# A change to a kernel

A Trainium2 kernel in raw Bass. Each change is traced through the code before it is run; then its result is given, and at the end why.

## The inputs

From the reference program:

~~~python
kernel_name = 'mk_decoder_postln_d2_seqx_r8_03e50f'
~~~

The reference program's inputs, by name, type and shape:

~~~text
x: float32 [128, 64, 128]
ctx_1024: float32 [128, 64, 128]
mask_Bx1xS2_if1: int32 [128, 1, 64]
L0_attn_Wq: float32 [128, 128]
L0_attn_Wk: float32 [128, 128]
L0_attn_Wv: float32 [256, 128]
L0_attn_Wg: float32 [256, 128]
L0_attn_Wgk1: float32 [32, 128]
L0_attn_Wgk2: float32 [128, 32]
L0_attn_bgk2: float32 [128]
L0_attn_Wout: float32 [128, 256]
L0_attn_rms_w: float32 [64]
L0_xattn_Wq: float32 [128, 128]
L0_xattn_bq: float32 [128]
L0_xattn_Wk: float32 [128, 128]
L0_xattn_bk: float32 [128]
L0_xattn_Wo: float32 [128, 128]
L0_xattn_bo: float32 [128]
L0_ffn_w_gate: float32 [512, 128]
L0_ffn_w_up: float32 [512, 128]
L0_ffn_w_down: float32 [128, 512]
L1_attn_W_attn: float32 [128, 384]
L1_attn_b_attn: float32 [384]
L1_attn_W_proj: float32 [128, 128]
L1_attn_b_proj: float32 [128]
L1_attn_temperature: float32 [1]
L1_xattn_Wq: float32 [128, 128]
L1_xattn_Wk: float32 [128, 128]
L1_xattn_Wv: float32 [128, 128]
L1_xattn_Wo: float32 [128, 128]
L1_ffn_base_w: float32 [128, 128]
L1_ffn_base_b: float32 [128]
L1_ffn_lora_A: float32 [128, 8]
L1_ffn_lora_B: float32 [8, 8, 128]
L1_ffn_router_w: float32 [8, 128]
L1_ffn_router_b: float32 [8]
~~~

## The kernel

This version passes the check below. Parts that the changes do not touch are left out, as marked.

~~~python
from contextlib import ExitStack
import numpy as np
import concourse.bass as bass
from concourse import mybir
SUBLAYERS = 6
NSEQ, SEQ, D = 128, 64, 128
P = 128
TILE = 2 * SEQ
NT = NSEQ * SEQ // TILE
G = 4
NG = NT // G
GW = G * TILE
# ... lines 13 to 15 left out
GH, GDK, GDV = 4, 32, 64
LEVELS = 6
HALF = SEQ // 2
# ... lines 19 to 21 left out
E, R = 8, 8
# ... lines 23 to 84 left out
def back(g, p, t, k, groups=NG):
    over, t = (t - k) // G, (t - k) % G
    g, p = g + over, (p + over) % 2
    if not 0 <= g < groups:
# ... lines 89 to 95 stand in the diff
        for n in range(t * self.parts // G, (t + 1) * self.parts // G):
            self.early(0, 0, n)
    def slot(self, n):
        for half in self.halves:
            half(n // G, n // G % 2, n % G)
DRAINS = 5
def sequence(parts):
    gla, *slotted, mix = parts
    for g in range(-1, NG):
        gla.body(g, g % 2, slotted[0].ahead if g == NG - 1 else lambda t: None)
        for part in parts:
            part.prepare(0, g)
    for i, part in enumerate(slotted):
        before = slotted[i - 1] if i else None
        after = slotted[i + 1] if i + 1 < len(slotted) else mix
        for g in range(part.groups):
            for other in parts:
# ... lines 113 to 122 stand in the diff
                            part.early(g + 1, 1 - g % 2, k)
                if not before and n < DRAINS:
                    gla.drain(n)
                if g + 1 == part.groups:
                    after.ahead(t)
    before = slotted[-1]
    for g in range(-2, NG + 2):
        if g + 2 < before.lag:
            before.slot(before.groups * G + g + 2)
        mix.body(g)
class Counts:
    def __init__(self, sh, nc, tag):
        self.nc, self.tag, self.sems = nc, tag, {}
        sh.counts.append(self)
        self.last, self.base, self.adopted = {}, {}, {}
    def new(self, *names):
        for n in names:
            self.sems[n] = self.nc.alloc_semaphore(name=f"{self.tag}_{n}")
    def adopt(self, other, names):
        for name, (theirs, total) in names.items():
            self.adopted[name], self.base[name] = other.sems[theirs], total
    def wait(self, eng, name, n):
        eng.wait_ge(self[name], self.base.get(name, 0) + n)
# ... lines 146 to 157 left out
    def free_group(self, eng, name, g, per, turn=2):
# ... lines 159 to 166 left out
class Stage:
    def __init__(self, sh, c, loads):
        self.sh, self.c, self.loads, self.programs = sh, c, loads, {}
# ... lines 170 to 174 left out
    def load(self, sp):
        for dst, src in self.loads:
            sp.dma_start(dst, src).then_inc(self.c["weights"], 16)
def tokens(sh, g, t=0, n=G):
# ... lines 179 to 227 left out
def tensor_scores(nc, S, still, spread, start=True, stop=True):
# ... lines 229 to 240 left out
def vector_softmax_in(nc, eng, c, S, mx, pe_in, g, t):
# ... lines 242 to 247 left out
    nc.vector.tensor_tensor(pe_in[:, pp, :].rearrange("q (r j k) -> q r j k", j=QH, k=SEQ), quads(S),
                            m.unsqueeze(3).to_broadcast([P, 4, QH, SEQ]), ALU.subtract).then_inc(c["sub"], 1)
# ... lines 250 to 252 left out
def attention_over_keys(nc, sh, ac, am, prev):
    with ExitStack() as ctx:
# ... lines 255 to 261 left out
        wq, wk, wv, wo = ([kept(f"{n}_{kind}", [P, D]) for kind in ("causal", "masked")] for n in ("wq", "wk", "wv", "wo"))
# ... lines 263 to 290 left out
        S = bank("S", 4)
# ... lines 292 to 297 left out
        loads = [(dst[:, :], x[n]) for i, x in enumerate((ac, am))
# ... lines 299 to 305 left out
        NW = 16 * len(loads)
        PREP, ZEROS = 9, 2 * G
        stage = Stage(sh, c, loads)
        c.last = {**{n: ("sub", 2 * NT) for n in range(4)}, 4: ("v", 4 * NG), 5: ("pT", 4 * NT),
                  6: ("h", 2 * NT), 7: ("h", 2 * NT)}
        stage.normed = lambda eng, g: eng.wait_ge(c["norm"], (g + 1) * G)
        @stage.on("sync")
        def _(sp):
            sp.wait_ge(c["prep"], PREP)
            sh.context_read(sp)
            for n in range(NG):
# ... lines 317 to 319 left out
                sp.dma_start(cT[:, p, :], am["ctx_T"][:, bass.ds(n * GW, GW)]).then_inc(c[f"ctx{p}"], 16)
# ... lines 321 to 326 left out
        def _(pool):
            def prepare(stage_, g):
                if stage_ == 2 and 4 <= g < 4 + 2 * G:
                    nc.gpsimd.memset(vz[:, (g - 4) // G, (g - 4) % G, :, :, :], 0.0).then_inc(c["zeros"], 1)
            def early(g, p, part):
                causal = g < NG
                if g == 0 and part == 0:
                    pool.wait_ge(c["weights"], NW)
# ... lines 335 to 344 left out
            def slot(g, p, t):
                if (n := back(g, p, t, 3, 2 * NG)) and n[2] == G - 1:
                    pool_moments(nc, pool, sh, b, c, n[0], n[1])
            return Part(early, (lambda g, p, t: None, slot), 3, groups=2 * NG, prepare=prepare)
        @stage.on("tensor")
        def _(pe):
            def prepare(stage_, g):
                if stage_ == 0 and g == -1:
                    pe.wait_ge(c["weights"], NW)
# ... lines 354 to 381 left out
            def early(g, p, part):
# ... lines 383 to 393 left out
                if part == 6:
                    c.await_nth(pe, "qT", g, 1, 1)
                    src = b.xT if causal else cT
# ... lines 397 to 466 left out
            def first(g, p, t):
# ... lines 468 to 480 left out
        def _(act):
# ... lines 482 to 490 left out
            def early(g, p, part):
# ... lines 492 to 519 left out
            def first(g, p, t):
# ... lines 521 to 536 left out
        def _(dve):
            def prepare(stage_, g):
# ... lines 539 to 569 left out
            def slot(g, p, t):
                if n := back(g, p, t, 3, 2 * NG):
                    weighted(*n)
                if n := back(g, p, t, 0, 2 * NG):
                    vector_softmax_in(nc, dve, c, S, mx, pe_in, n[0], n[2])
                if n := back(g, p, t, 3, 2 * NG):
                    gg, p2, tt = n
                    if tt == 0 and gg < NG:
                        c.await_nth(dve, "xr", gg, 1, 1)
                    vector_residual(nc, dve, sh, b, c, gg, p2, tt, OB[tt % 2][:, 2 * P:2 * P + D])
            return Part(lambda g, p, part: None, (lambda g, p, t: None, slot), 3, groups=2 * NG, prepare=prepare)
        return stage
def attention_over_queries(nc, sh, a, prev):
    with ExitStack() as ctx:
# ... lines 584 to 591 left out
        wq, wk, wo = (kept(n, [P, D]) for n in ("wq", "wk", "wo"))
# ... lines 593 to 610 left out
        S = bank("S", 4)
        E_ = bank("E")
        OB = bank("O", 2)
        OUT = bank("OUT")
# ... lines 615 to 618 left out
        loads = [(wq[:, :], a["wq"]), (wk[:, :], a["wk"]), (wo[:, :], a["wo"]),
# ... lines 620 to 622 left out
        NW = 16 * len(loads)
        PREP, ZEROS = 2, 1
        SPREADS = (2, 3, 4, 6)
        stage = Stage(sh, c, loads)
        c.last = {**{n: ("exp", NT) for n in range(4)}, 4: ("v", NG), 5: ("oT", NT), 6: ("oT", NT), 7: ("h", NT)}
        stage.normed = lambda eng, g: eng.wait_ge(c["norm"], (g + 1) * G)
# ... lines 629 to 634 left out
        def _(pool):
            def early(g, p, part):
# ... lines 637 to 651 left out
            def scale_values(g, p, t):
# ... lines 653 to 656 left out
                if g == 0 and t == 0:
                    pool.wait_ge(c["zeros"], ZEROS)
                c.free_last(pool, "pv", g, t, 2)
                nc.gpsimd.tensor_tensor(
                    vz[:, pp, :, :].rearrange("q r (j c) -> q (r j) c", c=40)[:, :, 0:HD],
                    vtok[:, p, t, :].rearrange("q (h c) -> q h c", c=HD),
                    rinv[:, pp, :].unsqueeze(2).to_broadcast([P, H, HD]), ALU.mult).then_inc(c["vz"], 1)
            def halve(g, p, t):
                if g == 0 and t == 0:
                    nc.gpsimd.memset(vz[:, :, :, :], 0.0).then_inc(c["zeros"], 1)
# ... lines 667 to 684 left out
        def _(pe):
            def project(w, src, name):
                nc.tensor.matmul(E_[:, :], w[:, :], src, start=True, stop=True).then_inc(c[name], 1)
            def early(g, p, part):
                if g == 0 and part == 0:
                    pe.wait_ge(c["weights"], NW)
# ... lines 691 to 743 left out
            def first(g, p, t):
# ... lines 745 to 753 left out
        def _(act):
            def early(g, p, part):
# ... lines 756 to 776 left out
            def first(g, p, t):
# ... lines 778 to 805 left out
        def _(dve):
            def prepare(stage_, g):
                if stage_ == 0 and g == 6:
                    dve.wait_ge(c["weights"], NW)
                    nc.vector.memset(qscale[:, :], float(-1 / np.sqrt(8.0))).then_inc(c["prep"], 1)
# ... lines 811 to 821 left out
            def slot(g, p, t):
                if n := back(g, p, t, 0):
                    gg, _, tt = n
                    pp = tt % 2
                    c.await_tile(dve, "scores", gg, tt)
                    c.free_last(dve, "direct", gg, tt, 2)
                    m = least[:, pp, :].rearrange("q (r j) -> q r j", j=QH)
                    nc.vector.tensor_reduce(m[:, LEFT:, :], quads(S)[:, LEFT:, :, :], X, ALU.min).then_inc(c["mx"], 1)
                    nc.vector.tensor_reduce(m[:, 0:LEFT, :], quads(S)[:, 0:LEFT, :, :], X, ALU.min).then_inc(c["my"], 1)
                    c.await_tile(dve, "my", gg, tt)
                    c.free_last(dve, "exp", gg, tt, 2)
                    nc.vector.tensor_tensor(pe_in[:, pp, :, :, :], quads(S)[:, 0:LEFT, :, :],
                                            m[:, 0:LEFT, :].unsqueeze(3).to_broadcast([P, LEFT, QH, SEQ]), ALU.subtract) \
                        .then_inc(c["sub"], 1)
                if n := back(g, p, t, 3):
                    gg, p2, tt = n
                    if tt == 0:
                        c.await_nth(dve, "xr", gg, 1, 1)
                    vector_residual(nc, dve, sh, b, c, gg, p2, tt, OUT[:, tt * D:(tt + 1) * D])
                if n := back(g, p, t, 1):
                    invert_sums(*n)
            return Part(lambda g, p, part: None, (lambda g, p, t: None, slot), 3, prepare=prepare)
        return stage
def live(g):
    return 0 <= g < NG
def gated_linear_attention(nc, sh, a):
    with ExitStack() as ctx:
# ... lines 849 to 853 left out
        VW = GH * GDV
        wq, wk = sb("wq", [P, D]), sb("wk", [P, D])
        wvg = sb("wvg", [P, 2 * VW])
        wg1, wg2, wz = sb("wg1", [GDK, D]), sb("wg2", [GDK, D]), sb("wz", [P, D])
        b3, rest1, rest2, part = (sb(n, [3, D]) for n in ("b3", "rest1", "rest2", "part"))
# ... lines 859 to 871 left out
        sh.early_end = nc.sbuf_base
# ... lines 873 to 875 left out
        sq = sb("sq", [P, 2, 2, VW])
        ss = sb("ss", [P, 2, G * GH])
        sse, lns, r0, r1, r2, r3, rs = (sb(n, [P, G * GH]) for n in ("sse", "lns", "r0", "r1", "r2", "r3", "rs"))
        y = sb("y", [P, 2, 2, VW])
        yg = sb("yg", [P, 2, 2, VW])
        yT = sb("yT", [P, 2, 2, VW])
        wout = sb("wout", [P, 2, D])
        rms = sb("rms", [P, 1])
# ... lines 884 to 886 left out
        sh.first_end = nc.sbuf_base
        sh.second_end = sh.first_end + 3 * INNER * 4
        GP = bank("GP", GH)
        E2 = bank("E", 2)
        EA, EB = E2[:, 0:512], E2[:, 512:1024]
# ... lines 892 to 912 stand in the diff
        def halves(ap, level, upper):
            m, n = span(level)
# ... lines 915 to 926 left out
            eng.wait_ge(c[name], g * 2 * per + i * per + n)
        stage = Stage(sh, c, loads)
# ... lines 929 to 934 stand in the diff
            nc.gpsimd.memset(ones[:, :], 1.0).then_inc(c["zeros"], 1)
            pool.wait_ge(c["zeros"], 2)
            nc.gpsimd.memset(low[:, :, :], 0.0).then_inc(c["zeros"], 1)
            nc.gpsimd.memset(qu[:, :, :, SEQ:], 0.0).then_inc(c["zeros"], 1)
            pool.wait_ge(c["zeros"], ZEROS)
            pool.wait_ge(c["weights"], NW)
            def coarse_keys(g, p, i, levels):
# ... lines 942 to 945 left out
                for level in levels:
                    nc.gpsimd.tensor_tensor(
                        halves(low[:, level, i * 256:(i + 1) * 256].rearrange("q (s k) -> q s k", k=SEQ), level, False),
                        nodes(ex[:, seqs, level * SEQ + HALF:(level + 1) * SEQ], level),
                        halves(kT[:, p, i * 256:(i + 1) * 256].rearrange("q (s k) -> q s k", k=SEQ), level, False),
                        ALU.mult).then_inc(c["low"], 1)
            def fine(g, p, i):
                seqs = slice(4 * i, 4 * i + 4)
                level = LEVELS - 2
                nc.gpsimd.tensor_tensor(nodes(up[:, level, seqs, :], level),
                                        nodes(ex[:, seqs, level * SEQ:level * SEQ + HALF], level),
                                        halves(qu[:, p, seqs, 0:SEQ], level, True), ALU.mult).then_inc(c["fine"], 1)
# ... lines 958 to 966 left out
            def gate_products(g, p):
                c.await_nth(pool, "sigmoid", g, 3, 3)
                for i in range(2):
                    nc.gpsimd.tensor_tensor(gate[:, p, 2 * i:2 * i + 2, :], gate[:, p, 2 * i:2 * i + 2, :],
                                            vg[:, p, 2 * i:2 * i + 2, VW:], ALU.mult).then_inc(c["gate"], 1)
# ... lines 972 to 991 left out
            def body(g, p, ahead):
# ... lines 993 to 1012 left out
                if live(g):
# ... lines 1014 to 1017 left out
            def drain(n):
# ... lines 1019 to 1022 left out
                    gated(NG - 1, 1, 1)
                if n == 3:
                    norm_scales(NG - 1, 1)
# ... lines 1026 to 1037 stand in the diff
                if g >= 1:
                    c.await_nth(pe, "ex", g - 1, G, G)
                for t in range(G):
                    last = nc.tensor.transpose(EA[:, t * TILE:(t + 1) * TILE],
                                               tokens(sh, g, t, 1), sh.ident[:, :])
                last.then_inc(c["xT_done"], 1)
            def gate_logits(g, p):
                c.await_nth(pe, "xT", g, 1, 1)
                nc.tensor.matmul(EA[:, :], ones[:, :], bias[:, :, :].rearrange("q t n -> q (t n)"), start=True, stop=False)
                for t in range(G):
                    last = nc.tensor.matmul(EA[:, t * D:(t + 1) * D], b.xT[:, p, t * TILE:(t + 1) * TILE], wz[:, :],
                                            start=False, stop=t == G - 1)
                last.then_inc(c["z_done"], 1)
            def queries(g, p):
                c.await_nth(pe, "xT", g, 1, 1)
                free_pair(pe, "yT", g, 0, 1, 2)
                nc.tensor.matmul(EB[:, :], wq[:, :], b.xT[:, p, :], start=True, stop=True).then_inc(c["q_done"], 1)
            def keys(g, p):
                c.await_nth(pe, "qT", g, 1, 1)
                nc.tensor.matmul(EB[:, :], wk[:, :], b.xT[:, p, :], start=True, stop=True).then_inc(c["k_done"], 1)
            def values_and_gates(g, p, t, bank_):
                nc.tensor.matmul(bank_[:, :], b.xT[:, p, t * TILE:(t + 1) * TILE], wvg[:, :],
# ... lines 1060 to 1119 left out
            def body(g, p, ahead):
                m, n, l, k = live(g), live(g + 1), live(g - 1), live(g - 2)
# ... lines 1122 to 1131 left out
                ahead(0)
                if n:
                    if l:
# ... lines 1135 to 1140 stand in the diff
                    queries(g + 1, 1 - p)
                if m:
                    if n:
# ... lines 1144 to 1193 left out
            def drain(n):
# ... lines 1195 to 1201 left out
                if n == 2:
                    output(NG - 1, 0)
                    output(NG - 1, 1)
# ... lines 1205 to 1210 stand in the diff
            act.wait_ge(c["zeros"], ZEROS)
            def inputs(g, p):
                c.await_nth(act, "xT_done", g, 1, 1)
# ... lines 1214 to 1235 left out
            def gates(g, p, step):
                if step == 0:
                    c.await_nth(act, "vg", g, G, G)
                    c.free_group(act, "yg", g, 2)
                    nc.scalar.activation(gate[:, p, :, :], vg[:, p, :, VW:], ACT.Exp, scale=-1.0).then_inc(c["sigmoid"], 1)
                if step == 1:
                    c.await_nth(act, "sigmoid", g, 1, 3)
                    nc.scalar.activation(gate[:, p, :, :], gate[:, p, :, :], ACT.Ln, bias=1.0).then_inc(c["sigmoid"], 1)
                if step == 2:
                    c.await_nth(act, "sigmoid", g, 2, 3)
                    nc.scalar.activation(gate[:, p, :, :], gate[:, p, :, :], ACT.Exp, scale=-1.0).then_inc(c["sigmoid"], 1)
# ... lines 1247 to 1263 left out
            def outputs(g, p, i):
                await_pair(act, "o_done", g, i, 1, 1)
                if i == 0:
                    c.free_group(act, "y", g, 2)
                nc.scalar.activation(o[:, p, 2 * i:2 * i + 2, :], OB[:, :].rearrange("q (t n) -> q t n", n=VW), ACT.Copy) \
                    .then_inc(c["o"], 1)
# ... lines 1270 to 1283 left out
            def body(g, p, ahead):
# ... lines 1285 to 1338 left out
            def drain(n):
# ... lines 1340 to 1347 left out
                if n == 4:
                    for t in range(G):
                        normalise(NG - 1, 1, t)
# ... lines 1351 to 1363 stand in the diff
            nc.vector.tensor_tensor(rest2[:, :], rest1[:, :], cut1[:, :], ALU.subtract).then_inc(c["split"], 1)
            dve.wait_ge(c["split"], 4)
            nc.vector.tensor_copy(cut2[:, :], rest2[:, :]).then_inc(c["split"], 1)
            nc.vector.tensor_scalar(part[:, :], cut0[:, :], sh.ident[0:3, 0:1], None, ALU.mult).then_inc(c["split"], 1)
            dve.wait_ge(c["split"], 6)
            nc.vector.scalar_tensor_tensor(rest1[:, :], cut1[:, :], sh.ident[0:3, 1:2], part[:, :], ALU.mult, ALU.add) \
                .then_inc(c["split"], 1)
            dve.wait_ge(c["split"], 7)
            nc.vector.scalar_tensor_tensor(b3[:, :], cut2[:, :], sh.ident[0:3, 2:3], rest1[:, :], ALU.mult, ALU.add) \
# ... lines 1373 to 1378 stand in the diff
                c.free_group(dve, "ex_done", g, G)
                nc.vector.scalar_tensor_tensor(g_[:, p, :], EA[:, :], 0.0, zl[:, :], ALU.min, ALU.subtract) \
                    .then_inc(c["g"], 1)
# ... lines 1382 to 1385 left out
            def upper(g, p, i):
# ... lines 1387 to 1390 left out
                for level in range(LEVELS - 2):
                    nc.vector.tensor_tensor(nodes(up[:, level, seqs, :], level),
                                            nodes(ex[:, seqs, level * SEQ:level * SEQ + HALF], level),
                                            halves(qu[:, p, seqs, 0:SEQ], level, True), ALU.mult).then_inc(c["up"], 1)
            def place(g, p, i):
# ... lines 1396 to 1408 left out
                base = (LEVELS - 2) * HALF
# ... lines 1410 to 1422 left out
            def mean_square(g, p):
                c.await_nth(dve, "ss", g, 2, 2)
                c.free_group(dve, "r", g, R, turn=1)
                nc.vector.tensor_scalar(sse[:, :], ss[:, p, :], 1.0 / GDV, LN_EPS, ALU.mult, ALU.add).then_inc(c["r"], 1)
# ... lines 1427 to 1436 left out
            def scaled(g, p, i):
# ... lines 1438 to 1458 left out
            def body(g, p, ahead):
# ... lines 1460 to 1482 left out
            def drain(n):
# ... lines 1484 to 1494 left out
            return Part(body=body, drain=drain)
        return stage
def quantised_ffn(nc, sh, a, prev):
    with ExitStack() as ctx:
# ... lines 1499 to 1515 left out
        ident = kept("ident", [P, P], F16)
# ... lines 1517 to 1525 left out
        sh.ffn_end = nc.sbuf_base
# ... lines 1527 to 1530 left out
        XT, HT = bank("XT", F16), bank("HT", F16)
        OUT = [bank("OUT0"), bank("OUT1")]
# ... lines 1533 to 1537 left out
        loads = [(w[0][:, :], a["w_gate_T"]), (w[1][:, :], a["w_up_T"]),
                 (w[2][:, :].rearrange("q (n d) -> q n d", n=NCH), a["w_down_T"].rearrange("(n q) d -> q n d", q=P))]
        NW = 16 * len(loads)
        def low_half(ap):
            return ap.bitcast(F16).rearrange("q (n two) -> q n two", two=2)[:, :, 0]
        stage = Stage(sh, c, loads)
        c.last = {0: ("hh", NT), 1: ("hh", NT), 2: ("hh", NT), 3: ("hh", NT), 4: ("xqT", NG), 5: ("hqT", NT),
                  6: ("h", NT), 7: ("h", NT)}
        stage.normed = lambda eng, g: eng.wait_ge(c["norm"], g + 1)
        @stage.on("gpsimd")
        def _(pool):
            nc.gpsimd.memset(ones[:, :], 1.0).then_inc(c["ones"], 1)
            nc.gpsimd.memset(back_off[:, :], -HALF_OFFSET).then_inc(c["ones"], 1)
            def early(g, p, part):
# ... lines 1552 to 1593 left out
            def slot(g, p, t):
                if n := back(g, p, t, 1):
                    quantise_inner(*n)
                if (n := back(g, p, t, 3)) and n[2] == G - 1:
                    norm_scales(n[0], n[1])
            return Part(early, (slot,), 3, parts=G)
        @stage.on("tensor")
        def _(pe):
            def prepare(stage_, g):
# ... lines 1603 to 1608 left out
            def early(g, p, part):
# ... lines 1610 to 1620 left out
            def slot(g, p, t):
                if n := back(g, p, t, 2):
                    gg, _, tt = n
                    if gg == 0 and tt == 0:
                        prev.c.freed(pe, 5, 6, 7)
                    c.await_tile(pe, "hr", gg, tt)
                    c.free_last(pe, "hqT", gg, tt, 1)
                    for n_ in range(NCH):
                        last = nc.tensor.transpose(HT[:, n_ * P:(n_ + 1) * P],
                                                   low_half(hr[:, tt % 2, n_ * P:(n_ + 1) * P]), ident[:, :])
                    last.then_inc(c["hqT_done"], 1)
                if n := back(g, p, t, 0):
                    gg, pp, tt = n
                    if gg == 0 and tt == 0:
                        prev.c.freed(pe, 0, 1, 2, 3)
                    c.await_nth(pe, "xqT", gg, 1, 1)
                    c.free_last(pe, "hh", gg, tt, 2)
                    x = xqT[:, pp, tt * TILE:(tt + 1) * TILE]
                    nc.tensor.matmul(GB[tt % 2][:, :], x, wi[0][:, :], start=True, stop=True)
                    nc.tensor.matmul(UB[tt % 2][:, :], x, wi[1][:, :], start=True, stop=True)
                    nc.tensor.matmul(GB[tt % 2][:, :], x, wi[0][:, :], start=True, stop=True).then_inc(c["gu"], 1)
                    nc.tensor.matmul(UB[tt % 2][:, :], x, wi[1][:, :], start=True, stop=True).then_inc(c["gu"], 1)
                if n := back(g, p, t, 2):
                    gg, _, tt = n
                    c.await_tile(pe, "hqT", gg, tt)
                    c.free_last(pe, "h", gg, tt, 2)
                    for n_ in range(NCH):
# ... lines 1648 to 1654 stand in the diff
                if g == 0 and part == 0:
                    act.wait_ge(c["ones"], 2)
                if part == 2:
# ... lines 1658 to 1667 left out
            def slot(g, p, t):
                if n := back(g, p, t, 2):
                    gg, _, tt = n
                    c.await_tile(act, "hqT_done", gg, tt)
                    c.free_last(act, "out_done", gg, tt, 2)
                    nc.scalar.activation(hqT[:, tt % 2, :], HT[:, 0:INNER], ACT.Identity, bias=back_off[:, 0:1]) \
                        .then_inc(c["hqT"], 1)
                if n := back(g, p, t, 0):
                    gg, pp, tt = n
                    if gg == 0 and tt == 0:
                        nc.scalar.preload_act_table_set("silu_and_others")
                    if tt == 0:
                        c.await_nth(act, "gs", gg, 1, 1)
                    c.await_nth(act, "gu", 2 * gg, 2 * tt + 1, G)
                    c.free_last(act, "hh", gg, tt, 2)
                    nc.scalar.activation(sg[:, tt % 2, :], GB[tt % 2][:, :], ACT.Silu,
# ... lines 1684 to 1690 stand in the diff
                if stage_ == 0 and g == -1:
                    dve.wait_ge(c["weights"], NW)
                    for i in range(3):
                        nc.vector.tensor_reduce(wabs[:, i:i + 1], w[i][:, :], X, ALU.add, apply_absolute_value=True) \
                            .then_inc(c["wabs"], 1)
                    nc.vector.tensor_copy(ident[:, :], sh.ident[:, :]).then_inc(c["wprep"], 1)
# ... lines 1697 to 1717 left out
            def early(g, p, part):
# ... lines 1719 to 1769 left out
            def slot(g, p, t):
                cur, out = back(g, p, t, 1), back(g, p, t, 3)
                if cur:
                    gate_up(*cur)
                    largest(*cur)
                if (n := back(g, p, t, 4)) and n[2] == G - 1:
                    shift(n[0], n[1])
                if out:
                    residual(*out)
                    stats(*out)
                if cur:
# ... lines 1781 to 1787 stand in the diff
        b = Shared()
        def sb(name, shape, dt=F32):
            return ctx.enter_context(nc.sbuf_tensor(f"mix_{name}", shape, dt))
# ... lines 1791 to 1794 left out
        W = E + R
# ... lines 1796 to 1800 left out
        weights, small = kept("weights", [P, D]), kept("small", [P, W])
        lora = kept("lora", [P, D])
        b3, rest1, rest2, part = (kept(n, [3, D + E]) for n in ("b3", "rest1", "rest2", "part"))
# ... lines 1804 to 1809 left out
        outer = sb("outer", [P, 2, G, E * R])
# ... lines 1811 to 1813 left out
        XT, OT = bank("XT"), bank("OT")
        OUT = [OUT0, bank("OUT1", 2)]
# ... lines 1816 to 1822 left out
        loads = [(b3[:, 0:D], a["base_b"].rearrange("(a n) -> a n", a=1).to_broadcast([3, D])),
# ... lines 1824 to 1827 left out
        NW = 16 * len(loads)
        stage = Stage(sh, c, loads)
        stage.normed = lambda eng, g: c.wait(eng, "norm", (g + 1) * G)
# ... lines 1831 to 1836 left out
        def _(pool):
            nc.gpsimd.memset(ones[:, :], 1.0).then_inc(c["zeros"], 1)
            nc.gpsimd.memset(small_bias[:, :, :], 0.0).then_inc(c["zeros"], 1)
# ... lines 1840 to 1853 left out
            def body(g):
# ... lines 1855 to 1858 left out
        def _(pe):
            def enter():
                pe.wait_ge(c["weights"], NW)
                pe.wait_ge(c["zeros"], 2)
                pe.wait_ge(c["split"], 10)
                pe.wait_ge(c["scaled"], 1)
                prev.c.freed(pe, 4)
            def turn_x(g):
                prev.normed(pe, NG + g)
                free(pe, "xT", g, 1, 1)
                for t in range(G):
                    last = nc.tensor.transpose(XT[:, t * TILE:(t + 1) * TILE], tokens(sh, g, t, 1), sh.ident[:, :])
                last.then_inc(c["xT_done"], 1)
            def routes(g):
# ... lines 1873 to 1875 left out
                free(pe, "outer", g, 1, 2)
                nc.tensor.matmul(SM[g % 2][:, 0:G * W], ones[:, :], small_bias[:, :, :].rearrange("q t n -> q (t n)"),
                                 start=True, stop=False)
                for t in range(G):
                    last = nc.tensor.matmul(SM[g % 2][:, t * W:(t + 1) * W], xT[:, g % 4, t * TILE:(t + 1) * TILE],
                                            small[:, :], start=False, stop=t == G - 1)
                last.then_inc(c["small"], 1)
            def turn_outer(g, p):
                c.await_nth(pe, "outer", g, 1, 1)
                if g == 0:
# ... lines 1886 to 1896 stand in the diff
                out = OUT[g % 2]
                for i in range(2):
                    nc.tensor.matmul(out[:, i * 512:i * 512 + 2 * D], ones[:, :], bias[:, :, :].rearrange("q t n -> q (t n)"),
                                     start=True, stop=False)
                for t in range(G):
# ... lines 1902 to 1907 stand in the diff
                    last = nc.tensor.matmul(out[:, at:at + D], outerT[rows, p, t // 2, :], lora[rows, :],
# ... lines 1909 to 1920 stand in the diff
        @stage.on("scalar")
        def _(act):
# ... lines 1923 to 1929 left out
            def turned(g, p):
                c.await_nth(act, "outerT_done", g, 1, 1)
                free(act, "out_done", g, 1, 2)
                nc.scalar.activation(outerT[:, p, :, :].rearrange("q i n -> q (i n)"), OT[:, 0:2 * TILE], ACT.Copy) \
# ... lines 1934 to 1939 left out
            def body(g):
# ... lines 1941 to 1950 left out
        def _(dve):
            def prepare(stage_, g):
                if stage_ == 0 and g == 8:
                    dve.wait_ge(c["weights"], NW)
                    nc.vector.tensor_copy(cut0[:, :], b3[:, :]).then_inc(c["split"], 1)
                    nc.vector.tensor_scalar(lora[:, :], lora[:, :], 2.0, None, ALU.mult).then_inc(c["scaled"], 1)
                    dve.wait_ge(c["split"], 1)
                    nc.vector.tensor_tensor(rest1[:, :], b3[:, :], cut0[:, :], ALU.subtract).then_inc(c["split"], 1)
                    dve.wait_ge(c["split"], 2)
                    nc.vector.tensor_copy(cut1[:, :], rest1[:, :]).then_inc(c["split"], 1)
                    dve.wait_ge(c["split"], 3)
                    nc.vector.tensor_tensor(rest2[:, :], rest1[:, :], cut1[:, :], ALU.subtract).then_inc(c["split"], 1)
                    dve.wait_ge(c["split"], 4)
                    nc.vector.tensor_copy(cut2[:, :], rest2[:, :]).then_inc(c["split"], 1)
                    nc.vector.tensor_scalar(part[:, :], cut0[:, :], sh.ident[0:3, 0:1], None, ALU.mult).then_inc(c["split"], 1)
                    dve.wait_ge(c["split"], 6)
                    nc.vector.scalar_tensor_tensor(rest1[:, :], cut1[:, :], sh.ident[0:3, 1:2], part[:, :], ALU.mult, ALU.add) \
                        .then_inc(c["split"], 1)
                    dve.wait_ge(c["split"], 7)
                    nc.vector.scalar_tensor_tensor(b3[:, :], cut2[:, :], sh.ident[0:3, 2:3], rest1[:, :], ALU.mult, ALU.add) \
                        .then_inc(c["split"], 1)
                    dve.wait_ge(c["split"], 8)
                    dve.wait_ge(c["zeros"], 2)
                    nc.vector.tensor_copy(bias[:, :, :], b3[:, 0:D].unsqueeze(1).to_broadcast([3, 2, D])).then_inc(c["split"], 1)
                    nc.vector.tensor_copy(small_bias[:, :, 0:E], b3[:, D:].unsqueeze(1).to_broadcast([3, G, E])) \
                        .then_inc(c["split"], 1)
            def logits(g):
                c.await_nth(dve, "small", g, 1, 1)
                x = logits_of(g)[:, :, 0:E]
                nc.vector.tensor_reduce(mx[:, :], x, X, ALU.max).then_inc(c["mx"], 1)
                c.await_nth(dve, "mx", g, 1, 1)
                nc.vector.tensor_tensor(lg[:, :, :], x, mx[:, :].unsqueeze(2).to_broadcast([P, G, E]), ALU.subtract) \
                    .then_inc(c["lg"], 1)
            def gates(g, p):
                c.await_nth(dve, "ee", g, 1, 1)
                nc.vector.tensor_reduce(esum[:, :], ee[:, :, :], X, ALU.add).then_inc(c["route"], 1)
                c.await_nth(dve, "route", g, 1, 3)
                nc.vector.reciprocal(rm[:, :], esum[:, :]).then_inc(c["route"], 1)
                c.await_nth(dve, "route", g, 2, 3)
                nc.vector.tensor_tensor(gt[:, :, :], ee[:, :, :], rm[:, :].unsqueeze(2).to_broadcast([P, G, E]), ALU.mult) \
                    .then_inc(c["route"], 1)
                c.await_nth(dve, "route", g, 3, 3)
                free(dve, "outerT_done", g, 1, 2)
                nc.vector.tensor_tensor(
                    outer[:, p, :, :].rearrange("q j (e r) -> q j e r", r=R),
                    logits_of(g)[:, :, E:].unsqueeze(2).to_broadcast([P, G, E, R]),
                    gt[:, :, :].unsqueeze(3).to_broadcast([P, G, E, R]), ALU.mult).then_inc(c["outer"], 1)
            def residual(g, p):
                c.await_nth(dve, "out_done", g, 1, 1)
                free(dve, "norm", g, G, 2)
                nc.vector.tensor_tensor(b.h[:, p, :, :].rearrange("q (b a) d -> q a b d", a=2),
                                        OUT[p][:, :].rearrange("q (a n) -> q a n", n=512)[:, :, 0:2 * D]
# ... lines 2003 to 2008 left out
            def moments(g, p):
                c.await_nth(dve, "stats", g, G, G)
                free(dve, "rstd", g, 4, 2)
# ... lines 2012 to 2022 stand in the diff
            return Part(lambda g, p, n: None, parts=G, body=body, prepare=prepare)
        return stage
def decoder(nc, d, out):
    sh = Shared()
    sh.dram, sh.counts = d, []
    with ExitStack() as ctx:
        sh.ctx = ctx
        def kept(name, shape, dt=F32):
            return ctx.enter_context(nc.sbuf_tensor(name, shape, dt, side="right"))
        sh.xs = kept("xs", [P, NT * D])
        sh.ident = kept("ident_sb", [P, P])
        sh.neg_half = kept("neg_half", [P, G])
        sh.cT = kept("context", [P, 2, GW])
        x_in = d["x"].rearrange("(t s) k d -> (s k) t d", s=2)
        x_out = out.rearrange("(t s) k d -> (s k) t d", s=2)
        CHUNKS = 8
        loaded = [nc.alloc_semaphore(name=f"loaded{n}") for n in range(CHUNKS)]
        stored = nc.alloc_semaphore(name="stored")
        sh.consts = nc.alloc_semaphore(name="consts")
        sh.arrived = lambda eng, g: eng.wait_ge(loaded[g * CHUNKS // NG], 16)
# ... lines 2043 to 2045 left out
        gla = gated_linear_attention(nc, sh, of("L0_attn_"))
        cross = attention_over_queries(nc, sh, dict(
            wq=d["L0_xattn_Wq"], wk=d["L0_xattn_Wk"], wo=d["L0_xattn_Wo"],
            bq=d["L0_xattn_bq"], bk=d["L0_xattn_bk"], bo=d["L0_xattn_bo"], ctx_T=d["ctx_T"]), gla)
        ffn = quantised_ffn(nc, sh, of("L0_ffn_"), cross)
        sh.context_read = lambda eng: eng.wait_ge(cross.c["k_done"], NG)
        keys = attention_over_keys(nc, sh, dict(
            wq=w[:, 0:D], wk=w[:, D:2 * D], wv=d["L1_attn_Wv_parity"], wo=d["L1_attn_W_proj"],
            bq=bias[0:D], bk=bias[D:2 * D], bv=bias[2 * D:3 * D], bo=d["L1_attn_b_proj"],
            temperature=d["L1_attn_temperature"]), dict(
            wq=d["L1_xattn_Wq_T"], wk=d["L1_xattn_Wk_T"], wv=d["L1_xattn_Wv_parity"], wo=d["L1_xattn_Wo_T"],
            mask=d["mask_Bx1xS2_if1"], ctx_T=d["ctx_T"]), ffn)
        mix = lora_mixture(nc, sh, of("L1_ffn_"), keys)
        stages = [gla, cross, ffn, keys, mix]
        with nc.Block() as block:
            @block.sync
            def _(sp):
                def load(n):
# ... lines 2064 to 2071 stand in the diff
                    load(n)
                cross.load(sp)
                mix.load(sp)
                cross.programs["sync"](sp)
                keys.programs["sync"](sp)
                for g in range(NG):
                    mix.normed(sp, g)
                    sp.dma_start(x_out[:, g * G:(g + 1) * G, :], tokens(sh, g).rearrange("q (t d) -> q t d", d=D)) \
                        .then_inc(stored, 16)
                sp.wait_ge(stored, NG * 16)
# ... lines 2082 to 2094 left out
        nc.clear_and_free_semaphores([s for c in sh.counts for s in c.sems.values()] + loaded + [stored, sh.consts])
# ... lines 2096 to 2128 left out
~~~

## The check

Each version is built for the chip and then run in the instruction-level simulator with its race detector on. The run must end, and the outputs must be finite and agree with the reference within bounds. A version can fail by a data race, a semaphore race, a deadlock, NaN or inf, wrong values, a read of memory that it has not written, or a refusal by the build. The simulator fills memory that was never written with NaN and refuses most reads of bytes that still belong to an earlier tile. The race detector takes semaphore waits and drains, with what follows from them, as order. Queue order serves between TensorE's matmuls and transposes, except in the row-tile case below; on another engine it does not order a compute instruction's write after an earlier compute instruction's read, whatever the distance. It also counts as data races, when nothing orders them, two engines on one PSUM bank and 32-partition quadrant, reads included; two matmuls from different row tiles of one tiling mode into one bank and quadrant; and two Pool instructions in which different Q7 cores both read or both write the same 16 partitions, the cores being counted from each operand's start partition. A wait on an engine's compute instruction covers its earlier compute instructions. Most reads of SBUF or PSUM bytes last written under another tensor's name are refused, padding included.

## Change 1, to the kernel above

~~~diff
--- before.py
+++ after.py
@@ -89,7 +89,9 @@
         return None
     return g, p, t
 class Part:
-    def __init__(self, early=None, halves=(), lag=0, parts=2 * G, groups=NG, body=None, drain=None, prepare=None):
+    def __init__(self, early=None, halves=(), lag=0, parts=2 * G, groups=NG, body=None, drain=None, prepare=None,
+                 leads=0):
+        self.leads = leads
         self.early, self.halves, self.lag, self.parts = early, halves, lag, parts
         self.groups, self.body, self.drain, self.prepare = groups, body, drain, prepare or (lambda stage, g: None)
     def ahead(self, t):
@@ -113,10 +115,12 @@
                 other.prepare(i + 1, g)
             for t in range(G):
                 n = g * G + t
-                if before and n < before.lag:
+                if before and part.leads <= n < before.lag:
                     before.slot(before.groups * G + n)
                 for h, half in enumerate(part.halves):
                     half(g, g % 2, t)
+                    if before and n < part.leads:
+                        before.slot(before.groups * G + n)
                     if g + 1 < part.groups:
                         for k in range((t * len(part.halves) + h) * part.parts // (G * len(part.halves)),
                                        (t * len(part.halves) + h + 1) * part.parts // (G * len(part.halves))):
@@ -892,21 +896,21 @@
         OB, OUT = bank("OB"), bank("OUT")
         gram_blocks = GP[:, :].rearrange("q (b w) -> q b w", w=256)
         c = Counts(sh, nc, "gla")
-        c.new("weights", "zeros", "split", "scaled", "wz_done", "wz",
+        c.new("first", "weights", "zeros", "split", "scaled", "wz_done", "wz",
               "xT_done", "xT", "z_done", "za", "ze", "zl", "g", "q_done", "qT", "k_done", "kT",
               "vg_done", "vg", "sigmoid", "gate", "ex_done", "ex", "up", "fine", "low", "gram", "cross", "at", "o_done", "o",
               "sq", "ss", "r", "r_ln", "r_exp", "y", "yg", "yT_done", "yT", "out_done", "h", "stats", "moments",
               "rstd", "norm")
         UP, FINE, LOW, AT, R = LEVELS - 2, 2, LEVELS - 1, LEVELS, 5
         ZEROS = 4
-        loads = [(wg1[:, :], a["Wgk1"]), (wg2[:, :], a["Wgk2_T"]),
-                 (b3[:, :], a["bgk2"].rearrange("(a n) -> a n", a=1).to_broadcast([3, D])),
-                 (wq[:, :], a["Wq_T"]), (wk[:, :], a["Wk_T"]), (wvg[:, 0:VW], a["Wv_T"]), (wvg[:, VW:], a["Wg_T"]),
-                 (wout[:, :, :], a["Wout_T"].rearrange("(f q) n -> q f n", f=2)),
-                 (rms[0:GDV, :], a["rms_w"].rearrange("(q a) -> q a", a=1)),
+        b.first_loads = [(b3[:, :], a["bgk2"].rearrange("(a n) -> a n", a=1).to_broadcast([3, D])),
+                         (wg1[:, :], a["Wgk1"]), (wg2[:, :], a["Wgk2_T"])]
+        b.projections = [(wq[:, :], a["Wq_T"]), (wk[:, :], a["Wk_T"]), (wvg[:, 0:VW], a["Wv_T"]),
+                         (wvg[:, VW:], a["Wg_T"]), (wout[:, :, :], a["Wout_T"].rearrange("(f q) n -> q f n", f=2))]
+        loads = [(rms[0:GDV, :], a["rms_w"].rearrange("(q a) -> q a", a=1)),
                  (rms[GDV:P, :], a["rms_w"].rearrange("(q a) -> q a", a=1)),
                  (decay[:, :], sh.dram["decay_sums"]), (node[:, :], sh.dram["node_mask"])]
-        NW = 16 * len(loads)
+        NF, NW = 16 * len(b.first_loads), 16 * (len(loads) + len(b.projections))
         def span(level):
             m = SEQ >> (level + 1)
             return m, HALF // m
@@ -929,6 +933,11 @@
         c.last = {**{n: ("at", 2 * NG * AT) for n in range(GH)}, 4: ("ex", NG * G), 5: ("yT", 2 * NG),
                   6: ("yT", 2 * NG), 7: ("h", 2 * NG)}
         stage.normed = lambda eng, g: eng.wait_ge(c["norm"], (g + 1) * G)
+        stage.loaded = lambda eng: eng.wait_ge(c["weights"], NW)
+        def load_first(sp):
+            for dst, src in b.first_loads:
+                sp.dma_start(dst, src).then_inc(c["first"], 16)
+        stage.load_first = load_first
         @stage.on("gpsimd")
         def _(pool):
             nc.gpsimd.memset(at[:, :, :, :, :], 0.0).then_inc(c["zeros"], 1)
@@ -1026,12 +1035,11 @@
             return Part(body=body, drain=drain)
         @stage.on("tensor")
         def _(pe):
-            pe.wait_ge(c["weights"], NW)
+            pe.wait_ge(c["first"], NF)
             pe.wait_ge(sh.consts, 16)
             nc.tensor.matmul(EA[:, 0:D], wg1[:, :], wg2[:, :], start=True, stop=True).then_inc(c["wz_done"], 1)
             pe.wait_ge(c["zeros"], ZEROS)
             pe.wait_ge(c["split"], 9)
-            pe.wait_ge(c["scaled"], 2)
             pe.wait_ge(c["wz"], 1)
             def turn_x(g, p):
                 sh.arrived(pe, g)
@@ -1135,6 +1143,9 @@
                         await_pair(pe, "o", g - 1, 1, 1, 1)
                     if m:
                         c.await_nth(pe, "vg", g, G, G)
+                    else:
+                        pe.wait_ge(c["weights"], NW)
+                        pe.wait_ge(c["scaled"], 2)
                     values_and_gates(g + 1, 1 - p, 0, OB)
                     if l:
                         await_pair(pe, "yT", g - 1, 0, 1, 1)
@@ -1205,6 +1216,8 @@
             return Part(body=body, drain=drain)
         @stage.on("scalar")
         def _(act):
+            for dst, src in b.projections:
+                act.dma_start(dst, src).then_inc(c["weights"], 16)
             nc.scalar.preload_act_table_set("natural_log_exp_and_others")
             act.wait_ge(c["wz_done"], 1)
             nc.scalar.activation(wz[:, :], EA[:, 0:D], ACT.Copy).then_inc(c["wz"], 1)
@@ -1351,13 +1364,11 @@
             return Part(body=body, drain=drain)
         @stage.on("vector")
         def _(dve):
-            dve.wait_ge(c["weights"], NW)
+            dve.wait_ge(c["first"], NF)
             dve.wait_ge(sh.consts, 16)
             nc.vector.tensor_copy(cut0[:, :], b3[:, :]).then_inc(c["split"], 1)
-            nc.vector.tensor_scalar(wq[:, :], wq[:, :], float(GDK) ** -0.5, None, ALU.mult).then_inc(c["scaled"], 1)
             dve.wait_ge(c["split"], 1)
             nc.vector.tensor_tensor(rest1[:, :], b3[:, :], cut0[:, :], ALU.subtract).then_inc(c["split"], 1)
-            nc.vector.tensor_scalar(wout[:, :, :], wout[:, :, :], rms[:, 0:1], None, ALU.mult).then_inc(c["scaled"], 1)
             dve.wait_ge(c["split"], 2)
             nc.vector.tensor_copy(cut1[:, :], rest1[:, :]).then_inc(c["split"], 1)
             dve.wait_ge(c["split"], 3)
@@ -1373,6 +1384,9 @@
                 .then_inc(c["split"], 1)
             dve.wait_ge(c["split"], 8)
             nc.vector.tensor_copy(bias[:, :, :], b3[:, :].unsqueeze(1).to_broadcast([3, G, D])).then_inc(c["split"], 1)
+            dve.wait_ge(c["weights"], NW)
+            nc.vector.tensor_scalar(wq[:, :], wq[:, :], float(GDK) ** -0.5, None, ALU.mult).then_inc(c["scaled"], 1)
+            nc.vector.tensor_scalar(wout[:, :, :], wout[:, :, :], rms[:, 0:1], None, ALU.mult).then_inc(c["scaled"], 1)
             dve.wait_ge(c["zeros"], ZEROS)
             def log_decay(g, p):
                 c.await_nth(dve, "zl", g, 1, 1)
@@ -1648,7 +1662,7 @@
                         last = nc.tensor.matmul(OUT[tt % 2][:, tt * D:(tt + 1) * D], hqT[:, tt % 2, n_ * P:(n_ + 1) * P],
                                                 wi[2][:, n_ * D:(n_ + 1) * D], start=n_ == 0, stop=n_ == NCH - 1)
                     last.then_inc(c["out_done"], 1)
-            return Part(early, (slot,), 2, parts=G, prepare=prepare)
+            return Part(early, (slot,), 2, parts=G, prepare=prepare, leads=2)
         @stage.on("scalar")
         def _(act):
             def early(g, p, part):
@@ -1684,7 +1698,7 @@
                                          scale=gs[:, pp, tt:tt + 1]).then_inc(c["sg"], 1)
                 if (n := back(g, p, t, 4)) and n[2] == G - 1:
                     normalise(n[0], n[1])
-            return Part(early, (slot,), 4, parts=G)
+            return Part(early, (slot,), 4, parts=G, leads=2)
         @stage.on("vector")
         def _(dve):
             def prepare(stage_, g):
@@ -1781,7 +1795,7 @@
                     scale_inner(*cur)
                 if out and out[2] == G - 1:
                     moments(out[0], out[1])
-            return Part(early, (slot,), 4, parts=G, prepare=prepare)
+            return Part(early, (slot,), 4, parts=G, prepare=prepare, leads=2)
         return stage
 def lora_mixture(nc, sh, a, prev):
     with ExitStack() as ctx:
@@ -1886,11 +1900,11 @@
                     prev.c.freed(pe, 5)
                 free(pe, "outerT", g, 1, 1)
                 for i in range(2):
-                    last = nc.tensor.matmul(OT[:, i * TILE:(i + 1) * TILE],
-                                            outer[:, p, 2 * i:2 * i + 2, :].rearrange("q t n -> q (t n)"),
-                                            sh.ident[:, :], start=True, stop=True)
+                    last = nc.tensor.transpose(OT[:, i * TILE:(i + 1) * TILE],
+                                               outer[:, p, 2 * i:2 * i + 2, :].rearrange("q t n -> q (t n)"),
+                                               sh.ident[:, :])
                 last.then_inc(c["outerT_done"], 1)
-            def outputs(g, p):
+            def base(g):
                 if g < 2:
                     prev.c.freed(pe, *((2, 3), (6, 7))[g])
                 free(pe, "h", g, 1, 2)
@@ -1902,6 +1916,8 @@
                     at = t % 2 * 512 + t // 2 * D
                     nc.tensor.matmul(out[:, at:at + D], xT[:, g % 4, t * TILE:(t + 1) * TILE], weights[:, :],
                                      start=False, stop=False)
+            def experts(g, p):
+                out = OUT[g % 2]
                 c.await_nth(pe, "outerT", g, 1, 1)
                 for t in range(G):
                     rows, at = slice((t % 2) * E * R, (t % 2 + 1) * E * R), t % 2 * 512 + t // 2 * D
@@ -1909,12 +1925,16 @@
                                             start=False, stop=t >= 2)
                 last.then_inc(c["out_done"], 1)
             def body(g):
+                if g == 0:
+                    base(g)
                 if live(g):
                     turn_outer(g, g % 2)
                 if g + 3 < NG:
                     turn_x(g + 3)
                 if live(g):
-                    outputs(g, g % 2)
+                    if g > 0:
+                        base(g)
+                    experts(g, g % 2)
                 if 0 <= g + 2 < NG:
                     routes(g + 2)
             return Part(lambda g, p, n: (enter(), body(-3)) if n == G - 1 else None, parts=G, body=body)
@@ -2012,11 +2032,14 @@
                 for t in range(G):
                     nc.vector.bn_aggr(b.mv[:, p, t, :], b.stats[:, p, t, :]).then_inc(c["moments"], 1)
             def body(g):
-                if live(g + 1):
+                if g == 0:
+                    logits(0)
+                    gates(0, 0)
+                if g >= 0 and live(g + 1):
                     logits(g + 1)
                 if live(g - 1):
                     residual(g - 1, (g - 1) % 2)
-                if live(g + 1):
+                if g >= 0 and live(g + 1):
                     gates(g + 1, (g + 1) % 2)
                 if live(g - 1):
                     moments(g - 1, (g - 1) % 2)
@@ -2064,8 +2087,10 @@
                     sp.dma_start(sh.xs[:, n * 8 * D:(n + 1) * 8 * D].rearrange("q (t d) -> q t d", d=D),
                                  x_in[:, n * 8:(n + 1) * 8, :]).then_inc(loaded[n], 16)
                 sp.dma_start(sh.ident[:, :], d["ident"]).then_inc(sh.consts, 16)
+                gla.load_first(sp)
+                load(0)
                 gla.load(sp)
-                load(0)
+                gla.loaded(sp)
                 ffn.load(sp)
                 keys.load(sp)
                 for n in range(1, CHUNKS):
~~~

### Trace

1. Diff, in order.
 - `Part`: new argument `leads=0`.
 - `sequence`: for `n < part.leads` the earlier stage's tail slot moves behind the new stage's halves.
 - GLA counters: new semaphore `first`. `loads` splits into `b.first_loads` (3), `b.projections` (5) and `loads` (4); new `NF`, `NW`.
 - GLA: `stage.loaded` and `stage.load_first`.
 - GLA PE: start wait becomes `first`, `scaled` wait removed; body gets `else:` with waits on `weights` and `scaled`.
 - GLA ScalarE: issues five projection DMAs.
 - GLA VectorE: starts on `first`; the scalings of `wq` and `wout` move behind the bias copy.
 - FFN PE, ScalarE, VectorE: `leads=2`.
 - Mix PE: `OT` filled by transpose; `outputs` split into `base` and `experts`, `base(0)` first in `body(0)`.
 - Mix VectorE: `logits(0)`, `gates(0)` move from `body(-1)` to `body(0)`.
 - Sync: `load_first`, `load(0)`, `gla.load`, `gla.loaded`.

2. Load counts. The old list had 12 loads, 192. Now `NF` = 16·3 = 48 and `NW` = 16·(4+5) = 144. `load_first` adds 48 to `first`; ScalarE adds 80 and `gla.load` 64 to `weights`, 144 together. Could a partial count satisfy a wait? The printed waits ask for the full 144 or 48, which is reached only when every DMA has landed. The Trainium skill's DMA page says only the full increment means that all data landed, and the full sum is what is asked.

3. Who reads what before `weights`? PE's first matmul reads `wg1`, `wg2`, both in `first`. VectorE's split chain reads `b3` (in `first`) and `sh.ident` (after `consts`). ScalarE's first work is `wz` from `EA` after `wz_done`. `wz` and `bias` are covered by `wz` and `split` 9: seven steps shown up to `rest1`, eight after `b3`, nine after `bias`. The `scaled` operations never incremented `split`, so their move leaves those numbers alone.

4. `wq`, `wk`, `wvg` on PE. In `body(-1)`: m = live(-1) false, n = live(0) true, l false. The `else` waits for `weights` 144 and `scaled` 2, then `values_and_gates(0, ...)` and `queries(0)` follow; `keys(0)` awaits `qT`. Lines 1122 to 1131 are left out; `turn_x` and `gate_logits` read only `xs`, `ident`, `bias` and `wz`. At g = 0 the `if m` path is taken, with the waits already behind it.

5. VectorE's in-place scaling. `dve.wait_ge(c["weights"], NW)` comes before both operations, so the ScalarE-issued writes of `wq` and `wout` and the `rms` loads have landed. PE reads only after `scaled` 2. Pool still waits for the whole `weights`. `node` and `decay` are covered for VectorE, PE and Pool by the same wait.

6. Could the new waits lock? ScalarE issues its five DMAs before any wait. SP reaches `gla.loaded` after issuing all of its own, and needs 144, of which 80 come unconditionally from ScalarE. `load(0)` is issued before that wait, so `sh.arrived` for the first groups is independent of it. No cycle there.

7. Legality of the moved DMAs. They are plain fp32 copies, now on the ScalarE queue, which the skill's DMA page lists as HWDGE for plain copies. `b.first_loads` needs `b` to exist where it is assigned; `b.xT` is used in the same function, while the line that creates it is not printed.

8. `leads=2`, cross to FFN. Cross VectorE has lag 3, so tails n = 0, 1, 2. On PE, ScalarE and VectorE n = 0 and 1 now follow FFN's slot; n = 2 precedes it as before. Pool keeps the old order.
 PE n = 0: FFN tile 0 waits `prev.c.freed(pe, 0, 1, 2, 3)`, that is `exp` ≥ NT, ahead of cross tail 0. ScalarE n = 0: Silu of tile 0 waits `gu`, also ahead of its cross tail 0. Is the last `exp` issued in the main loop or in tail 0? VectorE's `sub` runs at `back(..., 0)`, so its input is ready in the main loop, and `invert_sums` runs at back 1. ScalarE's lines 778 to 805 are left out. If `exp` runs at back 1, PE, ScalarE and `exp` form a cycle; at back 0 nothing waits. The printed lines do not show the former.

9. VectorE under `leads`. n = 0: `back(...,1)`, `back(...,3)` and `back(...,4)` all give None, so cross tail 0 runs at once. n = 1: `gate_up` and `largest` of tile 0 need `sg` and `gu`, both from n = 0 on ScalarE and PE. PE's transposes of tile 0 are at FFN back 2, n = 2, after cross tails 0, 1 and 2, so `freed(pe, 5, 6, 7)`, which needs the last `h`, keeps its former place behind tail 2. That matters, since `h` of the last tile comes from VectorE tail 2. Closed by the `part.leads <= n` branch.

10. Transpose into `OT`. `outer[:, p, 2i:2i+2, :]` is [128, 2·64] fp32, identity [128, 128] fp32, output 128 fp32 columns at offset i·128. The tensor-engine page allows a full 128×128 transpose into PSUM; `XT` is filled the same way. Nothing accumulates in `OT`, so clearing bits in its bank harms no open group provided `OUT` lies in other banks: the frees give `OT` bank 5 and `OUT` banks 2, 3 and 6, 7.

11. `base(0)` first. It waits `freed(2, 3)`: `sub` ≥ 2·NT, issued at back 0 in the keys main loop, so before the tails. The bias matmul opens each bank's group, xT matmuls accumulate with `start=False`, then the transposes into bank 5, `turn_x(3)` into bank 4, and `experts(0)` closes with `stop=t >= 2`. The bits of banks 2 and 3 stay set. `xT[0]` was needed by `routes(0)` in `body(-2)`. For g > 0 the order is `turn_outer`, `turn_x`, `base`, `experts`, as the old `outputs` had it.

12. Mix VectorE. Formerly `body(-1)` did group 0; now `body(0)` does `logits(0)`, `gates(0, 0)`, `logits(1)`, `gates(1, 1)`, and `body(1)` group 2. Each group appears once, in order, so `route` counts (3 per group) and `mx` hold. SM has two banks; `routes(2)` awaits `outer` 0 through `free(pe, "outer", 2, 1, 2)`, given by `gates(0)` in `body(0)`.

13. Does the delay lock? VectorE now does keys tail 2 (n = 2 at g = 0) before `logits(0)`. If ScalarE awaits `lg` 0 in its `body(-1)` ahead of work that VectorE's keys tail 2 needs, a cycle exists. PE's `body(-1)` does `turn_x(2)` and `routes(1)`, which need ScalarE's xT copies, not `outer`. ScalarE's keys slot and mix body (521 to 536, 1941 to 1950) are left out, so this stays open without a shown fault.

14. Weighing. The load split, scaling and PSUM regrouping each close on a printed line. The riskiest accesses are the reordered queues: `exp` against FFN tile 0, and ScalarE's `lg` wait against keys tail 2; a failure would be a deadlock. No printed line completes either cycle. The riskiest new read, `wvg` and `wq` on PE, is closed by the `else` waits. The forecast is a pass, with deadlock as the main alternative.

Verdict before the run: it passes the check (chance of passing: 69 in 100).

### Result

The version passed the check. It also gave the right result on a Trainium2 chip.

## Why change 1 passed

A near version failed with a data race:

~~~text
RaceCondition: Single-core race (core 0)
READ(gla_wvg) without proper synchronization with prior op WRITE(gla_wvg) that updates gla_weights to 48, but this READ only waited on gla_weights >= 0. The prior op is SDMA packets on HWDGE queue of Activation (qActDynamicHW) engines 0,1,2,3,4,5,6,7,8,9,10,11,12,13,14,15 (#2 on engine 0).
Prior Instruction I-21657 : ACT DMACopy out=[dt.float32@gla_wvg_set:[[512, 128], [1, 256]]] in=[dt.float32@in_L0_attn_Wv_T_set:[[256, 128], [1, 256]]] queue=qActDynamicHW mode=Copy oob_is_err=True cce_op=AluOpType.bypass single_packet=False ant_dge_precooked=True  update:S[gla_weights]+=16
[cut]
~~~

From that version to this one:

~~~diff
--- before.py
+++ after.py
@@ -1058,7 +1058,4 @@
                 last.then_inc(c["z_done"], 1)
             def queries(g, p):
-                if g == 0:
-                    pe.wait_ge(c["weights"], NW)
-                    pe.wait_ge(c["scaled"], 2)
                 c.await_nth(pe, "xT", g, 1, 1)
                 free_pair(pe, "yT", g, 0, 1, 2)
@@ -1147,4 +1144,7 @@
                     if m:
                         c.await_nth(pe, "vg", g, G, G)
+                    else:
+                        pe.wait_ge(c["weights"], NW)
+                        pe.wait_ge(c["scaled"], 2)
                     values_and_gates(g + 1, 1 - p, 0, OB)
                     if l:
@@ -1926,10 +1926,13 @@
                 last.then_inc(c["out_done"], 1)
             def body(g):
+                if g == 0:
+                    base(g)
                 if live(g):
-                    base(g)
                     turn_outer(g, g % 2)
                 if g + 3 < NG:
                     turn_x(g + 3)
                 if live(g):
+                    if g > 0:
+                        base(g)
                     experts(g, g % 2)
                 if 0 <= g + 2 < NG:
~~~

The easiest place to break was PE's first read of the projection weights. The change replaces PE's opening `pe.wait_ge(c["weights"], NW)` with a wait on `first`, while `wq`, `wk`, `wvg` and `wout` now arrive by DMAs that ScalarE issues. In `body(-1)`, `m` and `l` are false and `n` is true, so the first reader is `values_and_gates(g + 1, 1 - p, 0, OB)`, ahead of `queries`. The `else:` branch puts `pe.wait_ge(c["weights"], NW)` and `pe.wait_ge(c["scaled"], 2)` directly before it. `NW` is 16·(4 + 5) = 144, the sum of all nine loads, so the wait passes only when every one has landed.

The near version had the same two waits inside `queries`, one call too late. Its message fits: a READ of `gla_wvg` that "only waited on gla_weights >= 0", against the ACT DMACopy that fills columns 0 to 255 of `wvg`. The reading instruction is cut from the message; likely it is the matmul in `values_and_gates` for group 0.

The deciding rule is in the DMA page and the check: all data has landed only at the full completion increment, and a reader must be ordered after it by semaphore waits, drains or what follows from them. The message applies it.

The trace in hindsight. The forecast was right. Step 4 decided it: it found that `values_and_gates` runs before `queries` in `body(-1)` and that the `else` branch stands before both. Step 2's counts hold: 48 for `first`, 80 + 64 = 144 for `weights`. One list in step 4 is too short: `gate_logits` also reads `ones` and `b.xT`, the first behind PE's wait on `zeros` and the second behind its wait on `xT`, so the conclusion stands. Steps 8 and 13 left two possible cycles open on left-out ScalarE lines (when the cross `exp` is issued, and when mix awaits `lg`). The pass settles both for the simulator, and the separate correct run on a chip shows that this program ended there.

To carry over. When one start-up wait on loaded weights is split and moved later, find the first instruction on that engine that reads any of those weights, in call order for the first trip, and check that the moved wait stands before it.
